# # Residual-stack kernel: last-sample up-projection from a raw fp32 weight tile, double-buffered negative mean, and a reordered tail on PE, Pool and DVE

A Trainium2 kernel in raw Bass, reviewed for correctness before it was run.

## The reference

~~~python
import numpy as np
import jax
import jax.numpy as jnp
def _softmax(x, axis=-1):
    return jax.nn.softmax(x, axis=axis)
def _gelu(x):
    return jax.nn.gelu(x, approximate=True)
def _silu(x):
    return jax.nn.silu(x)
def _sigmoid(x):
    return jax.nn.sigmoid(x)
def _layernorm(x, axis=-1, eps=1e-05):
    m = jnp.mean(x, axis=axis, keepdims=True)
    v = jnp.var(x, axis=axis, keepdims=True)
    return (x - m) / jnp.sqrt(v + eps)
def _scatter_add(tgt, idx, src, axis=0):
    return tgt.at[idx].add(src)
def _segment_sum(src, seg, n):
    return jax.ops.segment_sum(src, seg, n)
kernel_name = 'mk_cond_resid_d4_seqx_r2_0e01d8'
def setup_inputs(seed: int=0):
    np.random.seed(seed)
    _w = jnp.asarray
    def _rec_inputs():
        import jax
        import jax.numpy as jnp
        _rk = jax.random.key(seed)
        x = -0.0003929 + 0.9999 * jax.random.normal(jax.random.fold_in(_rk, 1), (128, 128, 512), jnp.float32)
        _lenS = 128 - jax.random.randint(jax.random.fold_in(_rk, 7), (128,), 0, max(1, 128 // 4) + 1, jnp.int32)
        _lenS2 = 128 - jax.random.randint(jax.random.fold_in(_rk, 8), (128,), 0, max(1, 128 // 4) + 1, jnp.int32)
        itok_B_0_7 = jax.random.randint(jax.random.fold_in(_rk, 11), (128,), 0, 8, jnp.int32)
        condB_deltat = jax.random.uniform(jax.random.fold_in(_rk, 12), (128,), jnp.float32, 0.0, 1.99976)
        itok_B_0_63 = jax.random.randint(jax.random.fold_in(_rk, 13), (128,), 0, 64, jnp.int32)
        itok_B_0_8 = jax.random.randint(jax.random.fold_in(_rk, 14), (128,), 0, 9, jnp.int32)
        return (x, itok_B_0_7, condB_deltat, itok_B_0_63, itok_B_0_8)
    x, itok_B_0_7, condB_deltat, itok_B_0_63, itok_B_0_8 = _rec_inputs()
    def _L0_cond_setup():
        import jax, jax.numpy as jnp
        import numpy as np
        S, O, H = (8, 512, 512)
        B, N = (32, 256)
        key = jax.random.key(seed)
        k1, k2, k3, k4 = jax.random.split(key, 4)
        x = jax.random.normal(k1, (B, N, H), dtype=jnp.float32)
        subject_id = jax.random.randint(k2, (B,), 0, S)
        wbound = jnp.sqrt(2.0 / 6.0) * jnp.sqrt(3.0 / H)
        weight = jax.random.uniform(k3, (S, O, H), minval=-wbound, maxval=wbound, dtype=jnp.float32)
        bbound = 1.0 / jnp.sqrt(H)
        bias = jax.random.uniform(k4, (S, O), minval=-bbound, maxval=bbound, dtype=jnp.float32)
        return {'x': x, 'subject_id': subject_id, 'weight': weight, 'bias': bias}
    _L0_cond_all = _L0_cond_setup()
    _L0_cond_in = {k: v for k, v in _L0_cond_all.items() if k in ('weight', 'bias')}
    del _L0_cond_all
    def _L1_cond_setup():
        import jax, jax.numpy as jnp
        import numpy as np
        B, F, T = (128, 64, 512)
        key = jax.random.key(seed)
        k1, k2, k3, k4 = jax.random.split(key, 4)
        x = jax.random.normal(k1, (B, 2 * F, T), dtype=jnp.float32)
        delta_t = jax.random.uniform(k2, (B,), dtype=jnp.float32, minval=0.5, maxval=2.0)
        amplitudes = jax.random.uniform(k3, (F,), dtype=jnp.float32, minval=0.7, maxval=1.3)
        frequencies = jax.random.uniform(k4, (F,), dtype=jnp.float32, minval=0.0, maxval=2.0 * np.pi)
        return {'x': x, 'delta_t': delta_t, 'amplitudes': amplitudes, 'frequencies': frequencies}
    _L1_cond_all = _L1_cond_setup()
    _L1_cond_in = {k: v for k, v in _L1_cond_all.items() if k in ('amplitudes', 'frequencies')}
    del _L1_cond_all
    def _L2_cond_setup():
        import jax, jax.numpy as jnp
        import numpy as np
        NUM_CATEGORIES = 64
        INPUT_DIM = 512
        HIDDEN_DIM = 512
        B = 128
        S = 64
        key = jax.random.key(seed)
        kx, kc, kw = jax.random.split(key, 3)
        x = jax.random.normal(kx, (B, S, INPUT_DIM), dtype=jnp.float32)
        cat_ids = jax.random.randint(kc, (B,), 0, NUM_CATEGORIES, dtype=jnp.int32)
        W = 0.02 * jax.random.normal(kw, (NUM_CATEGORIES, INPUT_DIM, HIDDEN_DIM), dtype=jnp.float32)
        b = jnp.zeros((NUM_CATEGORIES, HIDDEN_DIM), dtype=jnp.float32)
        return {'x': x, 'cat_ids': cat_ids, 'W': W, 'b': b}
    _L2_cond_all = _L2_cond_setup()
    _L2_cond_in = {k: v for k, v in _L2_cond_all.items() if k in ('W', 'b')}
    del _L2_cond_all
    def _L3_cond_setup():
        import jax, jax.numpy as jnp
        import numpy as np
        LN_EPS = 1e-05
        key = jax.random.key(seed)
        ks = jax.random.split(key, 8)
        B, S, H, A, L = (32, 1024, 512, 128, 10)
        return {'hidden_states': jax.random.normal(ks[0], (B, S, H), dtype=jnp.float32), 'language_ids': jax.random.randint(ks[1], (B,), 0, L, dtype=jnp.int64), 'W1': jax.random.normal(ks[2], (L, H, A), dtype=jnp.float32) * (1.0 / np.sqrt(H)), 'b1': jnp.zeros((L, A), dtype=jnp.float32), 'W2': jax.random.normal(ks[3], (L, A, H), dtype=jnp.float32) * (1.0 / np.sqrt(A)), 'b2': jnp.zeros((L, H), dtype=jnp.float32), 'gamma': jnp.ones((L, H), dtype=jnp.float32), 'beta': jnp.zeros((L, H), dtype=jnp.float32)}
    _L3_cond_all = _L3_cond_setup()
    _L3_cond_in = {k: v for k, v in _L3_cond_all.items() if k in ('W1', 'b1', 'W2', 'b2', 'gamma', 'beta')}
    del _L3_cond_all
    return {'x': x, 'itok_B_0_7': itok_B_0_7, 'condB_deltat': condB_deltat, 'itok_B_0_63': itok_B_0_63, 'itok_B_0_8': itok_B_0_8, 'L0_cond_weight': _L0_cond_in['weight'], 'L0_cond_bias': _L0_cond_in['bias'], 'L1_cond_amplitudes': _L1_cond_in['amplitudes'], 'L1_cond_frequencies': _L1_cond_in['frequencies'], 'L2_cond_W': _L2_cond_in['W'], 'L2_cond_b': _L2_cond_in['b'], 'L3_cond_W1': _L3_cond_in['W1'], 'L3_cond_b1': _L3_cond_in['b1'], 'L3_cond_W2': _L3_cond_in['W2'], 'L3_cond_b2': _L3_cond_in['b2'], 'L3_cond_gamma': _L3_cond_in['gamma'], 'L3_cond_beta': _L3_cond_in['beta']}
def reference(x, itok_B_0_7, condB_deltat, itok_B_0_63, itok_B_0_8, L0_cond_weight, L0_cond_bias, L1_cond_amplitudes, L1_cond_frequencies, L2_cond_W, L2_cond_b, L3_cond_W1, L3_cond_b1, L3_cond_W2, L3_cond_b2, L3_cond_gamma, L3_cond_beta):
    import jax
    import jax.numpy as jnp
    def _L0_cond_ref(x, subject_id, weight, bias):
        import jax, jax.numpy as jnp
        import numpy as np
        S, O, H = (8, 512, 512)
        B, N = (32, 256)
        W = weight[subject_id]
        b = bias[subject_id]
        y = jnp.einsum('bnh,boh->bno', x, W) + b[:, None, :]
        return y
    def _L1_cond_ref(x, delta_t, amplitudes, frequencies):
        import jax, jax.numpy as jnp
        import numpy as np
        B, F, T = (128, 64, 512)
        Bn = x.shape[0]
        Fn = amplitudes.shape[0]
        a = amplitudes[None, :] ** delta_t[:, None]
        ang = frequencies[None, :] * delta_t[:, None]
        c = a * jnp.cos(ang)
        s = a * jnp.sin(ang)
        xr = x.reshape(Bn, Fn, 2, -1)
        x0, x1 = (xr[:, :, 0], xr[:, :, 1])
        out0 = c[..., None] * x0 - s[..., None] * x1
        out1 = s[..., None] * x0 + c[..., None] * x1
        return jnp.stack([out0, out1], axis=2).reshape(x.shape)
    def _L2_cond_ref(x, cat_ids, W, b):
        import jax, jax.numpy as jnp
        import numpy as np
        NUM_CATEGORIES = 64
        INPUT_DIM = 512
        HIDDEN_DIM = 512
        B = 128
        S = 64
        selected_W = W[cat_ids]
        selected_b = b[cat_ids]
        out = jnp.einsum('bsd,bdh->bsh', x, selected_W) + selected_b[:, None, :]
        return out
    def _L3_cond_ref(hidden_states, language_ids, W1, b1, W2, b2, gamma, beta):
        import jax, jax.numpy as jnp
        import numpy as np
        LN_EPS = 1e-05
        w1 = W1[language_ids]
        w2 = W2[language_ids]
        h = jnp.einsum('bsh,bha->bsa', hidden_states, w1) + b1[language_ids][:, None, :]
        h = jax.nn.relu(h)
        adapted = jnp.einsum('bsa,bah->bsh', h, w2) + b2[language_ids][:, None, :]
        x = hidden_states + adapted
        mean = jnp.mean(x, axis=-1, keepdims=True)
        var = jnp.mean(jnp.square(x - mean), axis=-1, keepdims=True)
        normed = (x - mean) * jax.lax.rsqrt(var + LN_EPS)
        return normed * gamma[language_ids][:, None, :] + beta[language_ids][:, None, :]
    x = x + _L0_cond_ref(x, itok_B_0_7, L0_cond_weight, L0_cond_bias)
    x = x + _L1_cond_ref(x, condB_deltat, L1_cond_amplitudes, L1_cond_frequencies)
    x = x + _L2_cond_ref(x, itok_B_0_63, L2_cond_W, L2_cond_b)
    x = x + _L3_cond_ref(x, itok_B_0_8, L3_cond_W1, L3_cond_b1, L3_cond_W2, L3_cond_b2, L3_cond_gamma, L3_cond_beta)
    return x
_drawn_inputs = setup_inputs
def setup_inputs(seed=0):
    import zlib
    import numpy as np
    out = dict(_drawn_inputs(seed))
    spreads = {'L2_cond_b': (0.0, 0.1),
     'L3_cond_b1': (0.0, 0.331),
     'L3_cond_b2': (0.0, 0.1),
     'L3_cond_gamma': (1.0, 0.2),
     'L3_cond_beta': (0.0, 0.1)}
    factors = {}
    for name, (base, spread) in spreads.items():
        noise = np.random.default_rng([zlib.crc32(name.encode()), seed]).standard_normal(out[name].shape)
        drawn = base * np.exp(spread * noise) if base else spread * noise
        out[name] = jnp.asarray(drawn.astype(out[name].dtype))
    for name, factor in factors.items():
        out[name] = (out[name] * factor).astype(out[name].dtype)
    return out
~~~

## The kernel before

This version passed the check below.

Parts that the change does not touch are left out, as marked.

~~~python
import concourse.bass as bass
from concourse import mybir
from contextlib import ExitStack
fp32 = mybir.dt.float32
fp32r = mybir.dt.float32r
i32 = mybir.dt.int32
ALU = mybir.AluOpType
ACT = mybir.ActivationFunctionType
LN_EPS = 1e-5
PI = 3.14159265358979
PI_BELOW = 3.1415925
TWO_PI = (6.28125, 1.9350051879882812e-3, 3.0199159819388e-7)
ROUND = 12582912.0
def conditioned_residual_stack(
    nc: bass.Bass,
    xT: bass.AP,
    subject: bass.AP,
    category: bass.AP,
    language: bass.AP,
    delta_t: bass.AP,
    W0T: bass.AP,
    b0: bass.AP,
# ... lines 23 to 33 left out
):
    B, P, C, N = xT.shape
    S, D = b0.shape
    K = b2.shape[0]
    L, A = b1T.shape[1], b1T.shape[0]
    XB, WB, RB, X3B, OB = 4, 3, 4, 2, 3
    LAST = B - 1
    WD = C * D
    RAW, RAWB = 7, 5
    FIRST_ROUNDED = 3
    PERIOD, HEAD, TAIL = 12, 2, 6
    COEF_FIRST, COEF_TURN = 24, 8
# ... lines 46 to 48 left out
    with ctx:
        def sb(name, shape, dt=fp32):
            return ctx.enter_context(nc.sbuf_tensor(name, shape, dt))
        def pb(name, shape):
            return ctx.enter_context(nc.psum_tensor(name, shape, fp32))
        def sem(name):
            return ctx.enter_context(nc.semaphore(name))
# ... lines 56 to 81 left out
        rows = [sb(f"rows{i}", [P, 3 * D]) for i in range(RB)]
        bias_of, gamma_of, beta_of = slice(0, D), slice(D, 2 * D), slice(2 * D, 3 * D)
        w1_in = [sb(f"w1_in{i}", [P, C * A]) for i in range(2)]
        x1 = sb("x1", [N, D])
        mix = sb("mix", [N, N])
        x2T_hi = sb("x2T_hi", [P, C * N], fp32r)
        x2T_lo = sb("x2T_lo", [P, C * N], fp32r)
        x3 = [sb(f"x3_{i}", [N, D]) for i in range(X3B)]
        x3_beta = [sb(f"x3_beta{i}", [N, D]) for i in range(2)]
        x3T = sb("x3T", [P, C * N])
        h = sb("h", [A, N])
        h_hi = sb("h_hi", [A, N], fp32r)
        h_lo = sb("h_lo", [A, N], fp32r)
        yb = [sb(f"yb{i}", [N, D]) for i in range(OB)]
        y_sum = sb("y_sum", [N, 1])
        neg_mean = sb("neg_mean", [N, 1])
        squares = sb("squares", [N, D])
        square_sum = sb("square_sum", [N, 1])
        var_eps = sb("var_eps", [N, 1])
        rstd = sb("rstd", [N, 1])
        ps_l0 = pb("ps_l0", [N, D])
        ps_mix = pb("ps_mix", [P, C * N])
        ps_l2 = pb("ps_l2", [N, D])
        ps_x3T = pb("ps_x3T", [P, C * N])
        ps_y = [pb(f"ps_y{i}", [N, D]) for i in range(2)]
        ps_hT = pb("ps_hT", [A, N])
        ps_diag = pb("ps_diag", [N, D])
        stats_cols = sb("stats_cols", [P, 44])
        icols = stats_cols[:, 8:12].bitcast(i32)
        cols = stats_cols[:, 0:5]
        dt_col = stats_cols[:, 5:6]
# ... lines 113 to 125 left out
        E = B + 1
# ... lines 127 to 130 left out
        sample_rows = nc.dram_tensor("sample_rows", [B, 3 * D], fp32, kind="Internal").ap()
        id_rows = yb[0][0:1, 0:2 * B].bitcast(i32)
        KL = K + L
# ... lines 134 to 210 left out
        y_made = sem("y_made")
        mean_made = sem("mean_made")
        squares_made = sem("squares_made")
        var_eps_made = sem("var_eps_made")
        rstd_made = sem("rstd_made")
        scaled_made = sem("scaled_made")
        out_made = sem("out_made")
        block = ctx.enter_context(nc.Block())
        def sample_of(eng, s):
            return eng.value_load(ids[0:1, bass.ds(s, 1)], min_val=0, max_val=B - 1)
        def subject_of(eng, s):
            return eng.value_load(ids[0:1, bass.ds(B + s, 1)], min_val=0, max_val=S - 1)
        def category_of(eng, s):
            return eng.value_load(ids[0:1, bass.ds(2 * B + s, 1)], min_val=0, max_val=K - 1)
        def language_of(eng, s):
            return eng.value_load(ids[0:1, bass.ds(3 * B + s, 1)], min_val=0, max_val=L - 1)
        def language_offset(eng, s):
            return eng.value_load(ids[0:1, bass.ds(6 * B + s, 1)], min_val=0, max_val=(L - 1) * D)
        def is_first(eng, s):
            return eng.value_load(ids[0:1, bass.ds(4 * B + s, 1)], min_val=0, max_val=1)
        def ordinal_of(eng, s):
            return eng.value_load(ids[0:1, bass.ds(5 * B + s, 1)], min_val=1, max_val=S + 2)
        def diagonal_of(tile):
            return bass.AP(tile[:, :].tensor, 0, [[WD, P], [D + P, C], [1, P]])
        def half_diagonal_of(tile, n):
            return bass.AP(tile[:, :].tensor, n * (C // 2) * (D + P), [[WD, P], [D + P, C // 2], [1, P]])
        def landed(s, n):
            return 16 * (s // n + 1)
        halves = (slice(0, WD // 2), slice(WD // 2, WD))
        wup_early = slice(0, WD)
        wup_late = slice(WD, L * D)
        wup_parts = [slice(n * WD // 2, min((n + 1) * WD // 2, L * D)) for n in range(-(-L * D // (WD // 2)))]
        @block.sync
        def _(sp):
            sp.dma_start(isubjects[:, 0:B], subject.partition_broadcast(P)).then_inc(subjects_loaded, 16)
            sp.dma_start(x_in[0][:, :], xT[0:1].rearrange("o p c n -> p (o c n)")).then_inc(x_loaded[0], 16)
            for e in range(2):
                sp.sem_inc(w0_lo_made[e], 2)
                sp.sem_inc(w0_loaded[e], 32)
                sp.sem_inc(b0_made[e], 2)
            def loads_of(j, s, n):
                return (s - j) * (16 // n) + 16 * (j // n) + 16
            def load_w0(s, j):
                e = j % 2
                first = is_first(sp, s)
                with sp.If(first):
                    sub, ordinal = subject_of(sp, s), ordinal_of(sp, s)
                    sp.wait_ge(w0_lo_made[e], 2 * ordinal)
                    sp.wait_ge(b0_made[e], ordinal)
                    sp.dma_start(w0_in[e][:, :], W0T[bass.ds(sub, 1)].rearrange("o p c d -> p (o c d)"))\
                        .then_inc(w0_loaded[e], 16)
                    sp.dma_start(b0_in[e][:, :], b0[bass.ds(sub, 1)].rearrange("o d -> (o d)").partition_broadcast(P))\
                        .then_inc(w0_loaded[e], 16)
            def load_x(s, k, j):
# ... lines 265 to 274 left out
            def load_rows(s, k, j):
# ... lines 276 to 279 left out
                if k >= RB:
                    sp.wait_ge(x3beta_made, s - RB + 1)
                    sp.wait_ge(scaled_made, s - RB + 1)
                sp.dma_start(rows[j % RB][:, :],
                             sample_rows[bass.ds(sample, 1)].rearrange("o d -> (o d)").partition_broadcast(P))\
                    .then_inc(rows_loaded[j % RB], 16)
            def load_w1(s, k, j):
                lang = language_of(sp, s) if k > 1 else sp.value_load(id_rows[0:1, B + k:B + k + 1], min_val=0, max_val=L - 1)
                if k >= 2:
                    sp.wait_ge(hT_done, s - 1)
                sp.dma_start(w1_in[j % 2][:, :], W1[:, bass.ds(lang, 1)].rearrange("p o c a -> p (o c a)"))\
                    .then_inc(w1_loaded[j % 2], 16)
            def store_out(s, j):
                sample = sample_of(sp, s)
                sp.wait_ge(out_made, s + 1)
                sp.dma_start(out[bass.ds(sample, 1)].rearrange("o n d -> n (o d)"), yb[j % OB][:, :])\
                    .then_inc(out_stored[j % OB], 16)
            def fetch_early_w0(s, tile):
                sub = sp.value_load(isubjects[0:1, s:s + 1], min_val=0, max_val=S - 1)
                for n in range(2):
                    sp.dma_start(tile[:, halves[n]],
                                 W0T[bass.ds(sub, 1), :, n * (C // 2):(n + 1) * (C // 2)].rearrange("o p c d -> p (o c d)"))\
                        .then_inc(w0_early_loaded[2 * s + n], 16)
                return sub
            def fetch_early_b0(s, sub):
                sp.dma_start(b0_sb[s][:, :], b0[bass.ds(sub, 1)].rearrange("o d -> (o d)").partition_broadcast(P))\
                    .then_inc(b0_loaded[s], 16)
            def load_raw(s, lang):
                if s >= RAWB:
                    sp.wait_ge(up_done, s - RAWB + 1)
                sp.dma_start(wup_raw[s % RAWB][:, :], Wup[:, bass.ds(lang, 1)].rearrange("p o d -> p (o d)"))\
                    .then_inc(raw_loaded[s % RAWB], 16)
            def load_wup(n, part):
                sp.dma_start(wup_sb[:, part], Wup.rearrange("p l d -> p (l d)")[:, part]).then_inc(wup_loaded[n], 16)
            for n, ids_dram in ((0, category), (1, language)):
                sp.dma_start(id_rows[:, n * B:(n + 1) * B], ids_dram).then_inc(id_rows_loaded, 16)
            sp.wait_ge(subjects_loaded, 32)
            sub = fetch_early_w0(0, w0_in[0])
            sp.wait_ge(id_rows_loaded, 32)
            load_w2(0, 0, 0)
            fetch_early_b0(0, sub)
            sp.dma_start(x_in[1][:, :], xT[1:2].rearrange("o p c n -> p (o c n)")).then_inc(x_loaded[1], 16)
            sp.dma_start(row_tables[0:K, :], b2).then_inc(tables_loaded, 16)
            sp.dma_start(row_tables[K:KL, :], bup).then_inc(tables_loaded, 16)
            sp.dma_start(gamma_in[K:KL, :], gamma).then_inc(tables_loaded, 16)
            sp.dma_start(beta_in[K:KL, :], beta).then_inc(tables_loaded, 16)
            sub = fetch_early_w0(1, w0_in[1])
# ... lines 327 to 332 left out
            for s in range(2):
                load_raw(s, language_of(sp, s))
            load_w2(2, 2, 2)
            load_x(3, 3, 3)
            load_raw(2, language_of(sp, 2))
            load_w2(3, 3, 3)
            load_x(4, 4, 4)
# ... lines 340 to 354 left out
                    store_out(s - 2, j - 2)
                if 0 < k < LAST - 1:
                    load_w1(s + 2, k + 2, j + 2)
                if k < LAST - 4:
                    load_w0(s + 5, j + 5)
            step(0, 0, 0)
            load_raw(3, language_of(sp, 3))
            step(1, 1, 1)
            load_raw(4, language_of(sp, 4))
            load_raw(5, language_of(sp, 5))
            load_wup(1, wup_late)
            load_raw(6, language_of(sp, 6))
            with nc.Fori(HEAD, B - TAIL - PERIOD + 1, PERIOD, engines=[sp.engine]) as i:
                for j in range(PERIOD):
                    step(i + j, PERIOD, HEAD + j)
            for s in range(B - TAIL, B):
                step(s, s, s)
            for s in range(B - 2, B):
                store_out(s, s)
            for b in range(OB):
                sp.wait_ge(out_stored[b], 16 * ((B - b + OB - 1) // OB))
        @block.gpsimd
        def _(pool):
            pool.iota(iplaces[:, 0:B], pattern=[[1, B]], base=0, channel_multiplier=0).then_inc(places_made, 1)
            pool.iota(iplaces[:, B:E], pattern=[[0, 1]], base=0, channel_multiplier=1).then_inc(places_made, 1)
            pool.iota(irank_row[:, 0:B // 2], pattern=[[1, B // 2]], base=0, channel_multiplier=0).then_inc(places_made, 1)
            pool.iota(irank_row[:, B // 2:B], pattern=[[-1, B // 2]], base=B - 1, channel_multiplier=0)\
                .then_inc(places_made, 1)
            pool.memset(weights, 1.0).then_inc(weights_made, 1)
            pool.memset(ident[:, :], 0.0).then_inc(zeroed, 1)
            pool.memset(signed_swap[:, :], 0.0).then_inc(zeroed, 1)
# ... lines 386 to 401 left out
            def coefficients(group, powers_so_far):
# ... lines 403 to 406 left out
                pool.wait_ge(power_taken, 2 * (coef_groups.index(group) + 1))
                pool.tensor_scalar(cos1[:, group], cos1[:, group], 1.0, None, ALU.add).then_inc(coef_made, 1)
            def fold_early_w0(s, n):
                pool.wait_ge(w0_early_loaded[2 * s + n], 16)
# ... lines 411 to 423 left out
            def fold_w2(s):
                pool.wait_ge(w2_loaded[s % WB], landed(s, WB))
                pool.tensor_tensor(diagonal_of(w2_in[s % WB]), diagonal_of(w2_in[s % WB]),
                                   ident[:, :].unsqueeze(1).broadcast_to([P, C, P]), ALU.add).then_inc(w2_folded, 1)
# ... lines 428 to 432 left out
            def inverse_deviation(s):
# ... lines 434 to 439 left out
                pool.tensor_tensor(rstd[:, :], var_eps[:, :], minus_half[:, :], ALU.pow).then_inc(rstd_made, 1)
            def rest_of_h(s):
                pool.wait_ge(up_done, s)
                pool.wait_ge(h_hi_made, s - RAW + 1)
                pool.tensor_tensor(h_lo[:, :], h[:, :], h_hi[:, :].bitcast(fp32), ALU.subtract).then_inc(h_lo_made, 1)
            def add_beta(s):
                pool.wait_ge(rows_loaded[s % RB], landed(s, RB))
                pool.wait_ge(x3_made, s + 1)
                if s >= 2:
# ... lines 449 to 468 left out
            pair_link(pool.tensor_tensor(cos1[:, 0:2], pair_power, pair_trig[:, 2:4], ALU.mult))
            pool.tensor_scalar(cos1[:, 0:2], cos1[:, 0:2], 1.0, None, ALU.add).then_inc(pair_made, 1)
            fold_w2(0)
            rest_of_x(1)
# ... lines 473 to 484 left out
            for s in range(1, B):
                pool.wait_ge(w2_lo_made, 2 * s + 2)
                if s >= 2:
                    inverse_deviation(s - 2)
                if s < LAST:
                    fold_w2(s + 1)
                if s - 1 >= RAW:
                    rest_of_h(s - 1)
                if s < LAST - 1:
                    rest_of_x(s + 2)
                add_beta(s - 1)
                if s < LAST - 2:
                    fold_w0(s + 3)
                if s < len(coef_groups):
                    powers(coef_groups[s])
                    coefficients(coef_groups[s], 2 + s)
            rest_of_h(LAST)
            inverse_deviation(LAST - 1)
            add_beta(LAST)
            inverse_deviation(LAST)
        @block.scalar
        def _(act):
            act.dma_start(isubjects[:, B:E], subject.rearrange("a b -> b a")).then_inc(subjects_loaded, 16)
            act.dma_start(pair_dt, delta_t[:, 0:2].partition_broadcast(P)).then_inc(pair_loaded, 16)
            act.dma_start(pair_freq, freq_tok).then_inc(pair_loaded, 16)
            act.dma_start(pair_amp, amp_tok).then_inc(pair_loaded, 16)
            act.dma_start(icols[:, 2:3], category.rearrange("a b -> b a")).then_inc(small_loaded, 16)
            act.dma_start(icols[:, 3:4], language.rearrange("a b -> b a")).then_inc(small_loaded, 16)
            def make_diag(s):
                if s >= 1:
                    act.wait_ge(mix_made, s)
                for n, group in enumerate(coef_groups):
                    if s == group.start:
                        act.wait_ge(coef_made, n + 1)
                act.activation(ps_diag[:, 0:N], ident[:, :], ACT.Copy, scale=cos1[:, s:s + 1]).then_inc(diag_made, 1)
            def round_x(s):
                if s >= 2:
                    act.wait_ge(l0_done, s - 1)
                act.wait_ge(x_loaded[s % XB], landed(s, XB))
                act.activation(x_hi[s % 2][:, :], x_in[s % XB][:, :], ACT.Copy).then_inc(x_hi_made, 1)
            def round_early_w0(s, n):
                act.wait_ge(w0_folded[s], n + 1)
                act.activation(w0_hi[s][:, halves[n]], w0_in[s][:, halves[n]], ACT.Copy).then_inc(w0_hi_made[n], 1)
            def round_w0(s, first):
                e = s % 2
                with act.If(first):
# ... lines 531 to 533 left out
                    for half in halves:
                        act.activation(w0_hi[e][:, half], w0_in[e][:, half], ACT.Copy)
            def round_w2(s, n):
                if n == 0:
                    act.wait_ge(w2_folded, s + 1)
                    if s >= 1:
                        act.wait_ge(w2_lo_made, 2 * s)
                        act.wait_ge(l2_hi_done, s)
                act.activation(w2_hi[:, halves[n]], w2_in[s % WB][:, halves[n]], ACT.Copy).then_inc(w2_hi_made, 1)
            def round_x2T(s):
                if s >= 1:
                    act.wait_ge(l2_done, s)
                act.wait_ge(mix_done, s + 1)
                act.activation(x2T_hi[:, :], ps_mix[:, :], ACT.Copy).then_inc(x2T_hi_made, 1)
            def relu_h(s, lang):
                if 1 <= s <= RAW:
                    act.wait_ge(up_done, s)
                elif s > RAW:
                    act.wait_ge(h_lo_made, s - RAW)
                act.wait_ge(hT_done, s + 1)
                act.activation(h[:, :], ps_hT[:, :], ACT.Relu, bias=b1_sb[:, bass.ds(lang, 1)]).then_inc(h_made, 1)
            def round_h(s):
                act.wait_ge(up_done, s)
                act.wait_ge(h_made, s + 1)
                act.activation(h_hi[:, :], h[:, :], ACT.Copy).then_inc(h_hi_made, 1)
            def square(s):
                act.wait_ge(y_made, s + 1)
                if s >= 1:
                    act.wait_ge(scaled_made, s)
                act.activation(neg_mean[:, :], y_sum[:, :], ACT.Copy, scale=-1.0 / D).then_inc(mean_made, 1)
                if s >= 1:
                    act.wait_ge(var_eps_made, s)
                act.wait_ge(mean_made, s + 1)
                act.activation(squares[:, :], ps_y[s % 2][:, :], ACT.Square, bias=neg_mean[:, 0:1],
                               accum_out=square_sum[:, :]).then_inc(squares_made, 1)
            def round_wup(n):
                act.activation(wup_hi[:, wup_parts[n]], wup_sb[:, wup_parts[n]], ACT.Copy).then_inc(wup_hi_made, 1)
            def copy_x3T(s, lang):
                if s >= 1:
                    act.wait_ge(hT_done, s)
                act.wait_ge(x3T_done, s + 1)
                for c in range(C):
                    act.activation(x3T[:, c * N:(c + 1) * N], ps_x3T[:, c * N:(c + 1) * N], ACT.Identity,
                                   bias=minus_bup[:, bass.ds(lang + c * L, 1)]).then_inc(x3T_made, 1)
            act.wait_ge(zeroed, 4)
            act.activation(idle_col, minus_half[:, :], ACT.Sin)
            round_x(0)
            act.dma_start(dt_col, delta_t.rearrange("a b -> b a")).then_inc(dt_loaded, 16)
            round_early_w0(0, 0)
            round_early_w0(0, 1)
            act.dma_start(b1_sb[:, :], b1T).then_inc(b1_loaded, 16)
            act.wait_ge(sorted_done, 1)
            act.activation(ids[:, 0:4 * B], ps_x3T[0:1, :], ACT.Copy).then_inc(ids_made, 1)
            act.activation(ids[:, 4 * B:6 * B], ps_l2[0:1, 0:2 * B], ACT.Copy).then_inc(ids_made, 1)
            act.activation(ids[:, 6 * B:7 * B], ps_x3T[0:1, 3 * B:4 * B], ACT.Copy, scale=float(D)).then_inc(ids_made, 1)
            act.wait_ge(dt_spread, 1)
            act.activation(dt_sorted[:, :], ps_y[1][:, 0:B], ACT.Copy).then_inc(dt_sorted_made, 1)
            act.wait_ge(pair_reduced, 1)
            act.activation(pair_trig, pair_red, ACT.Sin).then_inc(pair_trig_made, 1)
# ... lines 593 to 596 left out
            act.wait_ge(picks_turned, 1)
            act.activation(cat_onehot[0:KL, :], ps_y[0][0:KL, 0:B], ACT.Copy).then_inc(cat_made, 1)
            round_w2(0, 0)
            round_w2(0, 1)
# ... lines 601 to 604 left out
            act.wait_ge(bup_turned, 1)
            act.activation(minus_bup[:, :], ps_hT[:, 0:C * L], ACT.Copy, scale=-1.0).then_inc(minus_bup_made, 1)
            act.wait_ge(ids_made, 3)
            first, lang = is_first(act, 2), language_of(act, 0)
            for n, (part, bank) in enumerate(((bias_of, ps_y[1]), (gamma_of, ps_y[0]), (beta_of, ps_diag))):
                act.wait_ge(rows_gathered, n + 1)
                act.activation(gathered[:, part], bank[:, :], ACT.Copy).then_inc(rows_copied, 1)
            act.wait_ge(rows_copied, 3)
            act.dma_start(sample_rows, gathered[:, :]).then_inc(rows_stored, 16)
# ... lines 614 to 626 left out
            for s in range(1, B):
                lang_before, lang = lang, language_of(act, s)
                first = is_first(act, s + 2) if s < LAST - 1 else None
                if s >= 2:
                    relu_h(s - 1, lang_before)
                if s >= 2:
                    square(s - 2)
                if s - 1 >= RAW:
                    round_h(s - 1)
                if FIRST_ROUNDED <= s < FIRST_ROUNDED + len(wup_parts):
                    act.wait_ge(wup_loaded[0 if wup_parts[s - FIRST_ROUNDED].stop <= wup_early.stop else 1], 16)
                    round_wup(s - FIRST_ROUNDED)
                if s < LAST - 1:
                    round_x(s + 2)
                    round_w0(s + 2, first)
                if s < LAST:
                    round_w2(s + 1, 0)
                if s < LAST - 1:
                    make_diag(s + 2)
                copy_x3T(s, lang)
                if s < LAST:
                    round_x2T(s + 1)
                    round_w2(s + 1, 1)
            relu_h(LAST, lang)
            round_h(LAST)
            square(LAST - 1)
            square(LAST)
        @block.vector
        def _(dve):
            chain = [0]
            def link(ins):
                chain[0] += 1
                ins.then_inc(chained, 1)
                dve.wait_ge(chained, chain[0])
            def angles(part):
                if part == 0:
                    dve.wait_ge(dt_sorted_made, 1)
                    dve.wait_ge(pair_loaded, 16 * 3)
                    link(dve.tensor_scalar(ang.rearrange("p (e n) -> p e n", e=2),
                                           dt_sorted[:, :].unsqueeze(1).broadcast_to([N, 2, B]), pair_freq, None, ALU.mult))
                    link(dve.tensor_scalar(turns[:, 0:B], ang[:, 0:B], 0.5 / PI, 0.0, ALU.mult, ALU.add))
                    link(dve.tensor_scalar(turns[:, B:2 * B], ang[:, B:2 * B], 0.5 / PI, 0.25, ALU.mult, ALU.add))
                    link(dve.tensor_scalar(turns, turns, ROUND, None, ALU.add))
                    link(dve.tensor_scalar(turns, turns, ROUND, None, ALU.subtract))
                    return
                link(dve.scalar_tensor_tensor(out=angle, in0=turns, scalar=-TWO_PI[0], in1=ang,
                                              op0=ALU.mult, op1=ALU.add))
                for part in TWO_PI[1:]:
                    link(dve.scalar_tensor_tensor(out=angle, in0=turns, scalar=-part, in1=angle,
                                                  op0=ALU.mult, op1=ALU.add))
                link(dve.tensor_scalar(angle[:, B:2 * B], angle[:, B:2 * B], 0.5 * PI, None, ALU.add))
                dve.tensor_scalar(angle, angle, PI_BELOW, -PI_BELOW, ALU.min, ALU.max).then_inc(angles_reduced, 1)
            ranks = rank_row.rearrange("p (i e) -> p e i", e=2)
# ... lines 680 to 698 left out
            link(dve.scalar_tensor_tensor(out=compared, in0=keys[:, 0:B], scalar=keys[:, B:E], in1=weights,
                                          op0=ALU.is_lt, op1=ALU.mult, accum_out=rank))
            dve.tensor_scalar(onehot, rank_row, rank, None, ALU.is_equal).then_inc(onehot_made, 1)
            link(dve.tensor_scalar(later, rank, -2.0, 2.0 * B - 1.0, ALU.mult, ALU.add))
            link(dve.scalar_tensor_tensor(out=position, in0=rank, scalar=2.0, in1=later, op0=ALU.mult, op1=ALU.min))
# ... lines 704 to 717 left out
            link(dve.scalar_tensor_tensor(out=earlier, in0=later, scalar=far, in1=earlier, op0=ALU.mult, op1=ALU.add))
            dve.tensor_scalar(cols[:, 4:5], earlier, far, None, ALU.is_le).then_inc(onehot_made, 1)
            dve.tensor_scalar(picked[:, 0:K], row_places[:, 0:K], cols[:, 2:3], None, ALU.is_equal).then_inc(picks_made, 1)
            dve.tensor_scalar(picked[:, K:KL], row_places[:, 0:L], cols[:, 3:4], None, ALU.is_equal).then_inc(picks_made, 1)
            dve.wait_ge(pair_chained, 7)
            for part, before in zip(TWO_PI, (pair_ang, pair_red, pair_red)):
# ... lines 724 to 772 left out
            def finish_l2(s):
# ... lines 774 to 776 left out
                if s < 2:
                    dve.tensor_copy(x3[s % X3B][:, :], ps_l2[:, :]).then_inc(x3_made, 1)
                    return
                dve.wait_ge(rows_loaded[s % RB], landed(s, RB))
                dve.tensor_tensor(x3[s % X3B][:, :], ps_l2[:, :], rows[s % RB][:, bias_of], ALU.add).then_inc(x3_made, 1)
            def rest_of_wup(n):
                dve.wait_ge(wup_hi_made, n + 1)
                dve.tensor_tensor(wup_lo[:, wup_parts[n]], wup_sb[:, wup_parts[n]],
                                  wup_hi[:, wup_parts[n]].bitcast(fp32), ALU.subtract).then_inc(wup_lo_made, 1)
            def add_x3(s):
                y = ps_y[s % 2]
                dve.wait_ge(up_done, s + 1)
                if s >= 1:
                    dve.wait_ge(mean_made, s)
                dve.scalar_tensor_tensor(out=y[:, :], in0=y[:, :], scalar=1.0, in1=x3[s % X3B][:, :],
                                         op0=ALU.mult, op1=ALU.add, accum_out=y_sum[:, :]).then_inc(y_made, 1)
            def centre(s):
                y = ps_y[s % 2]
                if s < 2:
                    dve.wait_ge(rows_loaded[s], 16)
                dve.wait_ge(squares_made, s + 1)
                dve.scalar_tensor_tensor(out=y[:, :], in0=y[:, :], scalar=neg_mean[:, 0:1],
                                         in1=rows[s % RB][:, gamma_of],
                                         op0=ALU.add, op1=ALU.mult).then_inc(scaled_made, 1)
            def finish_norm(s):
                if s >= OB:
                    dve.wait_ge(out_stored[s % OB], landed(s, OB) - 16)
                dve.wait_ge(x3beta_made, s + 1)
                dve.wait_ge(scaled_made, s + 1)
                dve.wait_ge(rstd_made, s + 1)
                dve.scalar_tensor_tensor(out=yb[s % OB][:, :], in0=ps_y[s % 2][:, :], scalar=rstd[:, 0:1],
                                         in1=x3_beta[s % 2][:, :], op0=ALU.mult, op1=ALU.add).then_inc(out_made, 1)
            rest_of_early_w0(0, 0)
            rest_of_early_w0(0, 1)
            make_mix(0)
            finish_l0(0)
            rest_of_w2(0, 0)
# ... lines 814 to 826 left out
            def in_two_turns(s):
                return 18 <= s < 110
            for s in range(1, B):
                rest_of_w2(s, 0)
# ... lines 831 to 833 left out
                if s < LAST:
                    rest_of_w0(s + 1, (1,) if in_two_turns(s + 1) else (0, 1), first)
                rest_of_w2(s, 1)
                if s == 1:
                    angles(1)
                    finish_l2(1)
                    finish_l0(2)
                if s < LAST:
                    make_mix(s + 1)
                first = is_first(dve, s + 2) if s < LAST - 1 else None
                if s >= 2:
                    centre(s - 2)
                if s >= 2:
                    finish_l2(s)
                    finish_norm(s - 2)
                    if s < LAST:
                        finish_l0(s + 1)
                if in_two_turns(s + 2):
                    rest_of_w0(s + 2, (0,), first)
                add_x3(s - 1)
            centre(LAST - 1)
            finish_norm(LAST - 1)
            add_x3(LAST)
            centre(LAST)
            finish_norm(LAST)
        @block.tensor
        def _(pe):
            def stay_busy(n):
                for _ in range(n):
                    pe.matmul(ps_mix[:, 0:N], ident[:, :], ident[:, :], start=True, stop=True)
            pe.wait_ge(consts_made, 3)
            stay_busy(6)
            stay_busy(12)
            pe.wait_ge(onehot_made, 4)
            for n in range(4):
                pe.matmul(ps_x3T[0:1, n * B:(n + 1) * B], cols[:, n:n + 1], onehot, start=True, stop=True)
            pe.matmul(ps_l2[0:1, 0:B], cols[:, 4:5], onehot, start=True, stop=True)
            pe.matmul(ps_l2[0:1, B:2 * B], cols[:, 4:5], reached, start=True, stop=True).then_inc(sorted_done, 1)
            pe.wait_ge(dt_loaded, 16)
            pe.matmul(ps_y[1][:, 0:B], dt_col.broadcast_to([P, N]), onehot, start=True, stop=True).then_inc(dt_spread, 1)
            def turn_picks():
                pe.wait_ge(picks_made, 2)
                pe.transpose(ps_y[0][0:KL, 0:B], picked[:, 0:KL], ident[:, :]).then_inc(picks_turned, 1)
            def turn_bup():
                pe.wait_ge(tables_loaded, 16 * 4)
# ... lines 879 to 954 left out
                pe.wait_ge(x3_made, s + 1)
                for c in range(C):
                    mm = pe.transpose(ps_x3T[:, c * N:(c + 1) * N], x3[s % X3B][:, c * P:(c + 1) * P], ident[:, :])
                mm.then_inc(x3T_done, 1)
            def down(s):
                pe.wait_ge(w1_loaded[s % 2], landed(s, 2))
                if s >= 1:
                    pe.wait_ge(h_made, s)
                for c in range(C):
                    pe.wait_ge(x3T_made, C * s + c + 1)
                    mm = pe.matmul(ps_hT[:, :], w1_in[s % 2][:, c * A:(c + 1) * A], x3T[:, c * N:(c + 1) * N],
                                   start=(c == 0), stop=(c == C - 1))
                mm.then_inc(hT_done, 1)
            def up(s, offset):
                y = ps_y[s % 2]
                if s < RAW:
                    if s >= 2:
                        pe.wait_ge(out_made, s - 1)
                    pe.wait_ge(raw_loaded[s % RAWB], landed(s, RAWB))
                    pe.wait_ge(h_made, s + 1)
                    pe.matmul(y[:, :], h[:, :], wup_raw[s % RAWB][:, :], start=True, stop=True).then_inc(up_done, 1)
                    return
                here = bass.ds(offset, D)
                pe.wait_ge(out_made, s - 1)
                pe.wait_ge(h_hi_made, s - RAW + 1)
                if s == RAW:
                    pe.wait_ge(wup_hi_made, len(wup_parts))
                    pe.wait_ge(wup_lo_made, len(wup_parts))
                pe.matmul(y[:, :], h_hi[:, :], wup_hi[:, here], start=True, stop=False)
                pe.matmul(y[:, :], h_hi[:, :], wup_lo[:, here], start=False, stop=False)
                pe.wait_ge(h_lo_made, s - RAW + 1)
                pe.matmul(y[:, :], h_lo[:, :], wup_hi[:, here], start=False, stop=True).then_inc(up_done, 1)
            l0_front(0)
            l0_back(0)
            turn_picks()
            rotate(0)
            turn_bup()
            l2(0)
            gather_rows()
            gather_beta()
            transpose_x3(0)
            l0_front(1)
            l0_back(1)
            rotate(1)
            down(0)
            for s in range(1, B):
                if s < LAST:
                    l0_front(s + 1)
                l2(s)
                here = language_offset(pe, s - 1) if s - 1 >= RAW else None
                if s < LAST:
                    l0_back(s + 1)
                transpose_x3(s)
                if s == 1:
                    pe.wait_ge(rows_copied, 3)
                up(s - 1, here)
                if s < LAST:
                    rotate(s + 1)
                down(s)
            up(LAST, language_offset(pe, LAST))
def kernel(**inputs):
    import numpy as _np
    import concourse.bacc as _bacc
    from concourse import mybir as _mybir
    from concourse.bass_utils import run_bass_kernel_spmd as _run
    a = {name: _np.asarray(v) for name, v in inputs.items()}
    x = a["x"]
    B, N, D = x.shape
    P = 128
    C = D // P
    def feature_major(w):
        n, _, cols = w.shape
        return w.reshape(n, C, P, cols).transpose(0, 2, 1, 3)
    arrays = {
        "xT": feature_major(x.transpose(0, 2, 1)),
# ... lines 1030 to 1049 left out
    for name in arrays:
        arrays[name] = _np.ascontiguousarray(arrays[name])
        args.append(nc.dram_tensor(name, arrays[name].shape, _mybir.dt.from_np(arrays[name].dtype),
                                   kind="ExternalInput").ap())
    args.append(nc.dram_tensor("out", (B, N, D), fp32, kind="ExternalOutput").ap())
# ... lines 1055 to 1058 left out
~~~

## The change

The change shortens the drain after the last sample. Sample 127 skips the high/low split of `h` and multiplies `h` in fp32 by its own raw `Wup` slice, loaded late into an idle `wup_raw` slot, as the first seven samples already do. `neg_mean` gets two buffers, so the mean of the last sample need not wait for the centring of the one before. The last trips on PE, Pool and DVE are reordered so that the critical chain runs first.

~~~diff
--- before.py
+++ after.py
@@ -93,9 +93,9 @@
         h_hi = sb("h_hi", [A, N], fp32r)
         h_lo = sb("h_lo", [A, N], fp32r)
         yb = [sb(f"yb{i}", [N, D]) for i in range(OB)]
         y_sum = sb("y_sum", [N, 1])
-        neg_mean = sb("neg_mean", [N, 1])
+        neg_mean = [sb(f"neg_mean{i}", [N, 1]) for i in range(2)]
         squares = sb("squares", [N, D])
         square_sum = sb("square_sum", [N, 1])
         var_eps = sb("var_eps", [N, 1])
         rstd = sb("rstd", [N, 1])
@@ -235,8 +235,12 @@
         def half_diagonal_of(tile, n):
             return bass.AP(tile[:, :].tensor, n * (C // 2) * (D + P), [[WD, P], [D + P, C // 2], [1, P]])
         def landed(s, n):
             return 16 * (s // n + 1)
+        def raw_slot(s):
+            return s % RAWB if s < RAW else RAWB - 1
+        def raw_landed(s):
+            return landed(s, RAWB) if s < RAW else 16 * 2
         halves = (slice(0, WD // 2), slice(WD // 2, WD))
         wup_early = slice(0, WD)
         wup_late = slice(WD, L * D)
         wup_parts = [slice(n * WD // 2, min((n + 1) * WD // 2, L * D)) for n in range(-(-L * D // (WD // 2)))]
@@ -305,11 +309,11 @@
                 sp.dma_start(b0_sb[s][:, :], b0[bass.ds(sub, 1)].rearrange("o d -> (o d)").partition_broadcast(P))\
                     .then_inc(b0_loaded[s], 16)
             def load_raw(s, lang):
                 if s >= RAWB:
-                    sp.wait_ge(up_done, s - RAWB + 1)
-                sp.dma_start(wup_raw[s % RAWB][:, :], Wup[:, bass.ds(lang, 1)].rearrange("p o d -> p (o d)"))\
-                    .then_inc(raw_loaded[s % RAWB], 16)
+                    sp.wait_ge(up_done, s - RAWB + 1 if s < RAW else RAWB)
+                sp.dma_start(wup_raw[raw_slot(s)][:, :], Wup[:, bass.ds(lang, 1)].rearrange("p o d -> p (o d)"))\
+                    .then_inc(raw_loaded[raw_slot(s)], 16)
             def load_wup(n, part):
                 sp.dma_start(wup_sb[:, part], Wup.rearrange("p l d -> p (l d)")[:, part]).then_inc(wup_loaded[n], 16)
             for n, ids_dram in ((0, category), (1, language)):
                 sp.dma_start(id_rows[:, n * B:(n + 1) * B], ids_dram).then_inc(id_rows_loaded, 16)
@@ -366,8 +370,9 @@
             load_raw(6, language_of(sp, 6))
             with nc.Fori(HEAD, B - TAIL - PERIOD + 1, PERIOD, engines=[sp.engine]) as i:
                 for j in range(PERIOD):
                     step(i + j, PERIOD, HEAD + j)
+            load_raw(LAST, language_of(sp, LAST))
             for s in range(B - TAIL, B):
                 step(s, s, s)
             for s in range(B - 2, B):
                 store_out(s, s)
@@ -497,11 +502,10 @@
                     fold_w0(s + 3)
                 if s < len(coef_groups):
                     powers(coef_groups[s])
                     coefficients(coef_groups[s], 2 + s)
-            rest_of_h(LAST)
+            add_beta(LAST)
             inverse_deviation(LAST - 1)
-            add_beta(LAST)
             inverse_deviation(LAST)
         @block.scalar
         def _(act):
             act.dma_start(isubjects[:, B:E], subject.rearrange("a b -> b a")).then_inc(subjects_loaded, 16)
@@ -557,15 +561,15 @@
                 act.wait_ge(h_made, s + 1)
                 act.activation(h_hi[:, :], h[:, :], ACT.Copy).then_inc(h_hi_made, 1)
             def square(s):
                 act.wait_ge(y_made, s + 1)
-                if s >= 1:
-                    act.wait_ge(scaled_made, s)
-                act.activation(neg_mean[:, :], y_sum[:, :], ACT.Copy, scale=-1.0 / D).then_inc(mean_made, 1)
+                if s >= 2:
+                    act.wait_ge(scaled_made, s - 1)
+                act.activation(neg_mean[s % 2][:, :], y_sum[:, :], ACT.Copy, scale=-1.0 / D).then_inc(mean_made, 1)
                 if s >= 1:
                     act.wait_ge(var_eps_made, s)
                 act.wait_ge(mean_made, s + 1)
-                act.activation(squares[:, :], ps_y[s % 2][:, :], ACT.Square, bias=neg_mean[:, 0:1],
+                act.activation(squares[:, :], ps_y[s % 2][:, :], ACT.Square, bias=neg_mean[s % 2][:, 0:1],
                                accum_out=square_sum[:, :]).then_inc(squares_made, 1)
             def round_wup(n):
                 act.activation(wup_hi[:, wup_parts[n]], wup_sb[:, wup_parts[n]], ACT.Copy).then_inc(wup_hi_made, 1)
             def copy_x3T(s, lang):
@@ -647,9 +651,8 @@
                 if s < LAST:
                     round_x2T(s + 1)
                     round_w2(s + 1, 1)
             relu_h(LAST, lang)
-            round_h(LAST)
             square(LAST - 1)
             square(LAST)
         @block.vector
         def _(dve):
@@ -794,9 +797,9 @@
                 y = ps_y[s % 2]
                 if s < 2:
                     dve.wait_ge(rows_loaded[s], 16)
                 dve.wait_ge(squares_made, s + 1)
-                dve.scalar_tensor_tensor(out=y[:, :], in0=y[:, :], scalar=neg_mean[:, 0:1],
+                dve.scalar_tensor_tensor(out=y[:, :], in0=y[:, :], scalar=neg_mean[s % 2][:, 0:1],
                                          in1=rows[s % RB][:, gamma_of],
                                          op0=ALU.add, op1=ALU.mult).then_inc(scaled_made, 1)
             def finish_norm(s):
                 if s >= OB:
@@ -850,11 +853,11 @@
                         finish_l0(s + 1)
                 if in_two_turns(s + 2):
                     rest_of_w0(s + 2, (0,), first)
                 add_x3(s - 1)
+            add_x3(LAST)
             centre(LAST - 1)
             finish_norm(LAST - 1)
-            add_x3(LAST)
             centre(LAST)
             finish_norm(LAST)
         @block.tensor
         def _(pe):
@@ -966,14 +969,14 @@
                                    start=(c == 0), stop=(c == C - 1))
                 mm.then_inc(hT_done, 1)
             def up(s, offset):
                 y = ps_y[s % 2]
-                if s < RAW:
+                if s < RAW or s == LAST:
                     if s >= 2:
                         pe.wait_ge(out_made, s - 1)
-                    pe.wait_ge(raw_loaded[s % RAWB], landed(s, RAWB))
+                    pe.wait_ge(raw_loaded[raw_slot(s)], raw_landed(s))
                     pe.wait_ge(h_made, s + 1)
-                    pe.matmul(y[:, :], h[:, :], wup_raw[s % RAWB][:, :], start=True, stop=True).then_inc(up_done, 1)
+                    pe.matmul(y[:, :], h[:, :], wup_raw[raw_slot(s)][:, :], start=True, stop=True).then_inc(up_done, 1)
                     return
                 here = bass.ds(offset, D)
                 pe.wait_ge(out_made, s - 1)
                 pe.wait_ge(h_hi_made, s - RAW + 1)
@@ -1003,16 +1006,19 @@
                 l2(s)
                 here = language_offset(pe, s - 1) if s - 1 >= RAW else None
                 if s < LAST:
                     l0_back(s + 1)
-                transpose_x3(s)
+                if s < LAST:
+                    transpose_x3(s)
                 if s == 1:
                     pe.wait_ge(rows_copied, 3)
                 up(s - 1, here)
+                if s == LAST:
+                    transpose_x3(s)
                 if s < LAST:
                     rotate(s + 1)
                 down(s)
-            up(LAST, language_offset(pe, LAST))
+            up(LAST, None)
 def kernel(**inputs):
     import numpy as _np
     import concourse.bacc as _bacc
     from concourse import mybir as _mybir
~~~

## The check

The check is the build for the chip, then a run in the instruction-level simulator with its race detector on. The run must end, and the outputs must be finite and agree with the reference within bounds. The ways it can end:

A. it passes
B. a data race: two accesses to the same memory (SBUF, PSUM or DRAM) that nothing orders, a PSUM bank conflict among them
C. a semaphore race: a wait that different increments can meet, or an increment or clear that is not ordered with a wait and can change what the wait sees
D. deadlock or hang: instructions wait on each other for ever, whether the build finds the cycle, the simulator stops, or the run times out
E. NaN or inf turns up in an output or on the way
F. wrong values: finite, but they differ from the reference by more than the check allows
G. a read of memory that was never written or still holds another tile's data, or an access out of bounds
H. the build refuses the kernel: no space, an operand or instruction that the hardware rules do not allow, or a check of the builder such as low-precision accumulation
I. the chip stops the program with an error

## The review, before the run

Numbers used: B = 128, LAST = 127, RAW = 7, RAWB = 5, and `ps_y` and `neg_mean` alternate on `s % 2`.

**Raw slot for sample 127.** `raw_slot(127)` is 4. Among samples 0..6 only s = 4 uses slot 4, because 5 and 6 go to slots 0 and 1. `raw_loaded[4]` is therefore 16 after the early load and 32 after the new one, and `raw_landed(LAST)` is `16 * 2`. The refill waits for `up_done` ≥ 5, so `up(4)` has finished reading. `up(4)` itself waited for 16, so the two DMAs on this semaphore never overlap. For s < 7 both helpers reduce to the old expressions.

**SP order.** The Fori starts at 2, 14, ..., 110 and covers samples 2..121. `load_raw(LAST, ...)` follows it, and its wait was met long before. It cannot hold up the tail steps.

**Dropped increments.** `round_h` and `rest_of_h` now run for 7..126, giving 120 increments each. The largest waits are `up(126)` at 126-7+1 = 120 and `relu_h(127)` at 127-7 = 120. Nothing visible waits for 121.

**`h`.** `relu_h(127)` overwrites it after `h_lo_made` ≥ 120, so `rest_of_h(126)` has read it, and that waited for `round_h(126)`. `up(127)` waits for `h_made` ≥ 128. No later writer exists.

**`neg_mean`.** `square(s)` writes `neg_mean[s % 2]` after `scaled_made` ≥ s-1, which means `centre(s-2)` is done. That centre waited for `squares_made` ≥ s-1, so the ACT read of s-2 is covered too. Samples 0 and 1 meet fresh buffers. `squares` and `square_sum` remain guarded by `var_eps_made` ≥ s.

**`y_sum`.** It stays single. `add_x3(127)` waits for `mean_made` ≥ 127, so the mean of 126 has been taken. `square(126)` needs only `y_made` ≥ 127 and `scaled_made` ≥ 125 for that, both met in the DVE loop. The old condition on sample 127, `scaled_made` ≥ 127, would have conflicted with the new order; the new one is 126, met by `centre(125)`.

**PSUM.** Any two engines in one bank and quadrant at once collide (the Trainium skill, "PSUM — Partial Sum Buffer"). `up(127)` writes `ps_y[1]` after `out_made` ≥ 126, so `finish_norm(125)` has left it. While DVE runs `add_x3(127)` on `ps_y[1]`, ACT squares `ps_y[0]`. `centre(126)` returns to `ps_y[0]` only after `squares_made` ≥ 127.

**Cycles in the tail.**
- PE runs `l2(127)`, `up(126)`, `transpose_x3(127)`, `down(127)`, `up(127)`.
- `up(126)` needs `round_h(126)`, which ACT issues before `copy_x3T(127)`. It also needs `rest_of_h(126)`, which Pool issues after `inverse_deviation(125)`. Neither needs the delayed transpose.
- `relu_h(127)` needs `down(127)`, which needs `copy_x3T(127)`; `up(127)` follows.
- `add_x3(127)` needs `up(127)` and the mean of 126, and nothing from `centre(126)`.
- On Pool, `add_beta(LAST)` moves ahead of `inverse_deviation(126)`. It needs `x3_made` ≥ 128 and the release of `x3_beta[1]` by `finish_norm(125)`, whose `rstd` was produced earlier in the Pool loop.
- `finish_norm(126)` then gets its `rstd`, and `square(127)` its `var_eps_made` ≥ 127.

No loop closes.

**Numerics and build.** The fp32 matmul of `h` with `wup_raw` has the shapes and flags used for samples 0..6, and it is no less precise than the three-product split. `language_of(sp, LAST)` is in range. The second `neg_mean` costs 4 bytes of payload per partition. Every visible use of `neg_mean` is now indexed.

**Least trusted place.** The declaration of `wup_raw` is not shown. The kernel does alias startup storage (`id_rows` lies in `yb[0]`). If slot 4 shared bytes with something live late in the run, the new load would race or corrupt it. Nothing visible suggests that: the early raw loads overlap the steady buffers and the `wup_hi` rounding with no wait that such sharing would need. The hidden waits in `inverse_deviation`, `add_beta` and `finish_l2` are the second unknown, but the orders above tolerate the natural forms.

Chances: A 86%, B 4%, C 1%, D 3%, E 1%, F 2%, G 1%, H 1%, I 1%.

Forecast: A.

## The result

The version failed with a data race.

~~~text
RaceCondition: Single-core race (core 0)
WRITE(var_eps) without proper synchronization with prior op READ(var_eps) which is Pool instruction #859, but this WRITE is only synchronized with Pool instructions through #858.
Prior Instruction I-8982 :  PL TensorTensor wait:S[var_eps_made]>=127 out=[dt.float32@rstd_set:[[1, 128], [1, 1]]] in=[dt.float32@var_eps_set:[[1, 128], [1, 1]], dt.float32@minus_half_set:[[1, 128], [1, 1]]] op=AluOpType.pow  update:S[rstd_made]++1
Current Instruction I-8984 :  PL TensorScalarPtr wait:S[squares_made]>=128 out=[dt.float32@var_eps_set:[[1, 128], [1, 1]]] in=[dt.float32@square_sum_set:[[1, 128], [1, 1]], 0.001953125, 0.00001] op0=AluOpType.mult reverse0=False op1=AluOpType.add reverse1=False apply_transpose=False is_tensor_scalar_addr=False is_scalar_tensor_tensor=False is_tensor_tensor_scan=False negate_second_output=False  update:S[var_eps_made]++1
~~~

## The repair

A later version passed the same check. Against the failing version:

~~~diff
--- before.py
+++ after.py
@@ -499,18 +499,19 @@
                     rest_of_x(s + 2)
                 add_beta(s - 1)
                 if s < LAST - 2:
                     fold_w0(s + 3)
                 if s < len(coef_groups):
                     powers(coef_groups[s])
                     coefficients(coef_groups[s], 2 + s)
             add_beta(LAST)
             inverse_deviation(LAST - 1)
+            pool.wait_ge(rstd_made, LAST)
             inverse_deviation(LAST)
         @block.scalar
         def _(act):
             act.dma_start(isubjects[:, B:E], subject.rearrange("a b -> b a")).then_inc(subjects_loaded, 16)
             act.dma_start(pair_dt, delta_t[:, 0:2].partition_broadcast(P)).then_inc(pair_loaded, 16)
             act.dma_start(pair_freq, freq_tok).then_inc(pair_loaded, 16)
             act.dma_start(pair_amp, amp_tok).then_inc(pair_loaded, 16)
             act.dma_start(icols[:, 2:3], category.rearrange("a b -> b a")).then_inc(small_loaded, 16)
             act.dma_start(icols[:, 3:4], language.rearrange("a b -> b a")).then_inc(small_loaded, 16)
~~~

## Why

`inverse_deviation(s)` on Pool has two steps, and the message prints one line of each. A `TensorScalarPtr` waits on `squares_made`, writes `var_eps` and raises `var_eps_made`. A `TensorTensor` pow waits on `var_eps_made`, reads `var_eps` and raises `rstd_made`. The tile is single: `var_eps = sb("var_eps", [N, 1])`.

**Which trips.** `var_eps_made` rises once per sample from s = 0, so the read with `S[var_eps_made]>=127` belongs to sample 126. `squares_made` rises once per sample too, so the write with `S[squares_made]>=128` belongs to sample 127. Both are on Pool, in the pair `inverse_deviation(LAST - 1)`, `inverse_deviation(LAST)`. For these two the detector does not take Pool's program order as an ordering. It wants a semaphore path.

**The path in the failing version.** `squares_made` = 128 comes from `square(127)` on ACT. That had waited for:
- `var_eps_made` ≥ 127, so the `var_eps` write of sample 126 is done;
- `y_made` ≥ 128, from `add_x3(127)`;
- `scaled_made` ≥ 126 and `mean_made` ≥ 128.

The first reaches sample 126's write but not the pow after it. That fits "only synchronized with Pool instructions through #858" while the read is #859. `add_x3(127)` now follows the loop directly. The last `rstd_made` wait DVE has then passed is that of `finish_norm(125)`, which is 126. The pow of 126 raises `rstd_made` to 127, so nothing covers it.

**Why it passed before.** The only visible wait on `rstd_made` is in `finish_norm`: `dve.wait_ge(rstd_made, s + 1)`. In the loop, `add_x3(s)` comes after `finish_norm(s - 1)`, so DVE had passed `rstd_made` ≥ s. The old tail kept this, with `finish_norm(LAST - 1)` before `add_x3(LAST)`. Thus `y_made` = 128 implied `rstd_made` ≥ 127, and `square(127)` passed that on through `squares_made`. Moving `add_x3(LAST)` ahead cut this path, while nothing on Pool replaced it.

The weaker `scaled_made` wait in `square` is not the cause. `centre(126)` precedes `finish_norm(126)`, so even `scaled_made` ≥ 127 would not have implied the pow. The visible waits of `add_beta(LAST)` give no cover either: `x3_made` ≥ 128 comes from `finish_l2(127)`, before `finish_norm(125)`.

**The repair.** `pool.wait_ge(rstd_made, LAST)` is its only added line. `inverse_deviation` 0 to 126 give exactly 127 increments, and the 127th is attached to the pow that reads `var_eps`. Pool therefore starts sample 127's write only when that read has completed. This is a real ordering, not a silenced check. It cannot deadlock, since Pool waits for an instruction it has already issued. The early `add_x3(LAST)` stays, and so do the raw `Wup` slot, the paired `neg_mean` and the PE order; those last three were not at fault.

**Not settled.** The rest of `inverse_deviation` is left out, so what orders sample 127's `rstd` write after `finish_norm(126)` is not visible. The repaired run passed, so the detector found an order there. Restoring the old DVE order alone should also remove this race; not run.

## On a chip

Harm on a chip looks unlikely, though no chip run is shown. The Trainium skill, "GPSIMD Engine Reference", says each Q7 core serves its own 16 partitions of every instruction and moves on once its share is done, and warns of partitions that a different core wrote. Here read and write touch the same partitions, so each core would finish its read before its write. That is an inference, and the page reports no measurement of this write-after-read case.

## The review in hindsight

The review stopped at "`add_x3(127)` needs `up(127)` and the mean of 126, and nothing from `centre(126)`". That is true, but it says what the moved instruction needs, and not what its old place gave to others. Between the two places stood `finish_norm(LAST - 1)` with `dve.wait_ge(rstd_made, s + 1)`, the only visible wait on `rstd_made`. Everything downstream of `y_made` = 128 had inherited that wait.

The buffer list covers `h`, `neg_mean`, `y_sum`, `squares` and `square_sum`, but has no entry for `var_eps` or `rstd`. Both are declared single. The printed pow shows the read of `var_eps` and the increment of `rstd_made`. Looking for who waits on `rstd_made` before `square(127)` would have found only 126 where 127 was needed.

Most of the body of `inverse_deviation` was left out, and the review named its hidden waits. But it closed that doubt with "the orders above tolerate the natural forms" without trying one. The natural form, a `squares_made` wait, a write, a `var_eps_made` wait and a pow, is what the message shows, and it races.

A smaller slip: the old `scaled_made` ≥ 127 wait "would have conflicted with the new order". It closes no cycle, since `centre(126)` does not depend on `square(127)`; it would only have delayed that square.

## What to carry to other kernels

When an instruction is moved ahead of another on its engine, list the waits it no longer stands behind, and find every buffer on other engines whose reuse relied on its increment carrying them. Program order between two instructions of one engine on a single-buffered tile may not satisfy this race detector; the two on Pool here needed a semaphore path. A wait on the write's increment does not cover the read that follows it; the wait must rest, directly or through other waits, on an increment that comes only once the last read is done, as `pool.wait_ge(rstd_made, LAST)` does.
